# A change to a kernel

A Trainium2 kernel in raw Bass for eight cores. Each change is traced through the code before it is run; then its result is given, and at the end why.

## The inputs

The reference program's inputs, by name, type and shape, before any split over the cores:

~~~text
x: float32 [8, 112, 1024]
ctx_4096: float32 [8, 375, 1024]
L0_attn_W_in: float32 [4096, 1024]
L0_attn_conv_w: float32 [2048, 4]
L0_attn_conv_b: float32 [2048]
L0_attn_W_x: float32 [96, 2048]
L0_attn_W_dt: float32 [2048, 64]
L0_attn_b_dt: float32 [2048]
L0_attn_A_log: float32 [2048, 16]
L0_attn_D: float32 [2048]
L0_attn_W_out: float32 [1024, 2048]
L0_ffn_router_weight: float32 [64, 1024]
L0_ffn_router_bias: float32 [64]
L0_ffn_expert_bias: float32 [64, 1024]
~~~

## The kernel

This version passes the check below.

~~~python
import concourse.bass as bass
from concourse import mybir
from contextlib import ExitStack
F32 = mybir.dt.float32
ALU = mybir.AluOpType
ACT = mybir.ActivationFunctionType
AX = mybir.AxisListType
NCORES = 8
L, H = 112, 1024
DI, NS, R, KC = 2048, 16, 64, 4
SK, E = 375, 64
P = 128
NI, NK = DI // P, H // P
HALF = H // 2
SSM = R + 2 * NS
SC = SK // 3
LN_EPS, RMS_EPS = 1e-5, 1e-6
LOG_EXP = "natural_log_exp_and_others"
GT = 4
NG = NI // GT
ST = 2
NU = 4
SUBS = NI // ST
UPS = NS // NU
UNITS = SUBS * UPS
UPG = UNITS // NG
W = GT * L
RUNS = NU * ST
LAST = UNITS - UPS
GROUPS = SUBS + 1
LAG = 2
DECAYS, DRIVES, STATES = 2, 3, 4
SLOTS = 11
USES = [("x", t) for t in range(NI)] + [("gate", t) for t in range(NI)] + [("out", t) for t in range(NI)]
USE = {what: n for n, what in enumerate(USES)}
CONTEXT_AT = 2 * NI
PIECES = [[(0, 2), (2, 4), (4, 6), (6, 8)], [(0, 4), (4, 8)], [(0, 4), (4, 6), (6, 8)]]
BEFORE = [sum(len(p) for p in PIECES[:k]) for k in range(len(PIECES))]
QUARTER = H // 4
MEAN, VAR, LOGV, RSTD = range(24, 28)
TAKEN = -3.4028234663852886e38
WARM = 5
DT_PARTS = [(0, 2), (2, 4), (4, 8), (8, 12), (12, 16)]
BC_AT = 20
GATE_TILES = {2: [4], 3: [5], 5: [6, 7], 6: [8], 8: [9], 9: [10], 10: [11], 12: [12], 13: [13], 14: [14], 15: [15]}
DT_PE = {0: 1, 3: 2, 8: 3, 13: 4}
OUT_TILES = {17: [0], 18: [1, 2], 19: [3], 21: [4], 22: [5], 23: [6], 25: [7, 8], 26: [9], 27: [10], 29: [11], 31: [12]}
BACK_PE = {5.5: 0, 9.5: 1, 13.5: 2, 18: 3, 22: 4, 25.5: 5, 29.5: 6}
LATE_SUMS = [6, 10, 14, 15, 18, 19, 22, 26, 27, 31]
SOFT_ACT = {0.5: 1, 3.5: 2, 8.5: 3, 13.5: 4}
LOG_ACT = {1: 1, 5.5: 2, 9.5: 3, 15: 4}
GATE_ACT = {1.5: 0, 7: 1, 11.5: 2, 16: 3}
ROWS_ACT = {6: 0, 9.5: 1, 13.5: 2, 17: 3, 21.5: 4, 25.5: 5, 29: 6}
POOL_DRIVES = {1: 3, **{UPS * s: UPS * s + UPS - 1 for s in range(1, SUBS)}}
BY_POOL = sorted(POOL_DRIVES.values())
POOL_PAIRS = sorted({q // UPS for q in BY_POOL})
KMEAN_ACT = {19.5: 0, 20.5: 1, 23.5: 2}
STEP_DVE = {2.5: 1, 7: 2, 12.5: 3, 17: 4}
DRIVE_DVE = {3: 1, 7: 2, 15: 3, 22: 4}
GATE_DVE = {3: 0, 8: 1, 13: 2, 17.5: 3}
GATED_DVE = {7: 0, 11.5: 1, 15: 2, 19: 3, 23: 4, 27: 5, 30.5: 6}
CONST = {"conv_w": (0, NI * KC), "conv_b": (NI * KC, NI), "a_log": (NI * (KC + 1), NI * NS),
         "d_skip": (NI * (KC + 1 + NS), NI)}
NCONST = NI * (KC + 2 + NS)
def decoder_layer(nc, x, ctx, ctx_t, w_in, w_out, w_x, w_dt, consts, means, w_router, b_router, e_bias, out):
    bc_rows = nc.dram_tensor("bc_rows", (NS, 2 * L), F32, kind="Internal").ap()
    kmean_row = nc.dram_tensor("kmean_row", (SK,), F32, kind="Internal").ap()
    with ExitStack() as stack:
        def sb(name, shape):
            return stack.enter_context(nc.sbuf_tensor(name, shape, F32))
        def bank(name, banks=1):
            return stack.enter_context(nc.psum_tensor(name, [P, 512 * banks], F32))
        def sem(name):
            return stack.enter_context(nc.semaphore(name))
        rows = sb("rows", [L, H])
        xn = sb("xn", [L, H])
        xnT = sb("xnT", [P, NK, L])
        xs = sb("xs", [P, NI, L])
        xd = sb("xd", [P, NI, L])
        wr = sb("wr", [P, SLOTS, NK * P])
        wx = sb("wx", [P, NI, SSM])
        wdt = sb("wdt", [R + 1, DI])
        cst = sb("cst", [P, NCONST])
        a_neg = sb("a_neg", [P, NI, NS])
        mean_w = sb("mean_w", [SSM, SSM])
        ident = sb("ident", [P, P])
        ssm = sb("ssm", [SSM, L])
        ssm_sq = sb("ssm_sq", [SSM, L])
        ssm_rs = sb("ssm_rs", [SSM, 2, L])
        ts = sb("ts", [R + 1, L])
        bc = sb("bc", [SSM, L])
        bc_all = sb("bc_all", [P, NS, 2, L])
        b1 = sb("b1", [P, NU, L])
        soft = sb("soft", [P, 3, W])
        gate = sb("gate", [P, 3, W])
        sg = sb("sg", [P, NI, L])
        dt = sb("dt", [P, NI, L])
        u_pool = sb("u_pool", [P, 2, ST, L])
        drv = sb("drv", [P, DRIVES, RUNS, L])
        h = sb("h", [P, STATES, RUNS, L])
        y_t = sb("y_t", [L, 2, ST * P])
        v = sb("v", [P, NI, L])
        kT = sb("kT", [P, NK, SK])
        kv = sb("kv", [SC, 3, H])
        rw = sb("rw", [P, NK, E])
        rb = sb("rb", [P, E])
        eb = sb("eb", [E, H])
        ones = sb("ones", [P, 1])
        kmean = sb("kmean", [SC, 3])
        kmean_all = sb("kmean_all", [P, SK])
        logit = sb("logit", [L, E])
        eps = sb("eps", [P, 2])
        stats = sb("stats", [L, 3, 28])
        e_s = sb("e_s", [L, SK])
        eT = sb("eT", [SC, 3, L])
        sm = sb("sm", [L, 16])
        e_r = sb("e_r", [L, E])
        rest = sb("rest", [L, E])
        w_r = sb("w_r", [L, E])
        rT = sb("rT", [E, L])
        res = sb("res", [L, H])
        def const(name):
            at, n = CONST[name]
            return cst[:, at:at + n]
        cw = const("conv_w").rearrange("p (i k) -> p i k", i=NI)
        cb = const("conv_b")
        dsk = const("d_skip")
        D = [bank("decay0", 2), bank("decay1", 2)]
        U, YB = bank("u"), bank("y")
        M = [bank("shared0"), bank("shared1")]
        DA, DB = [d[:, 0:512] for d in D], [d[:, 512:1024] for d in D]
        decay = [d[:, 0:RUNS * L].rearrange("p (r t) -> p r t", r=RUNS) for d in D]
        u = U[:, 0:W].rearrange("p (j t) -> p j t", j=GT)
        Y = [YB[0:L, 0:ST * P]] * (SUBS - 1) + [YB[0:L, 0:P], DA[0][0:L, 0:P]]
        YT = [YB[:, ST * P:ST * (P + L)]] * (SUBS - 1) + [YB[:, ST * P:ST * P + L], DA[0][:, P:P + L]]
        OUT = M
        XB = [DA[0], DB[0], DA[1], DB[1]]
        XNT = [(M[0], M[1], U, YB), (DA[1], DB[1]), (DA[1], DB[1], YB)]
        SCORE, TURNED = DB[0], DA[0]
        ET = (DA[0], DA[1], DB[1])
        PV = (YB, U, M[0])
        MIX = (M[0], M[1], DA[1], DB[1])
        DT_BANK = (M[0], M[0], M[1], M[0], M[1])
        GATE_BANK = (M[1], M[0], M[1], M[0])
        x_in = [sem("x_in0"), sem("x_in1")]
        const_in, wx_in, wdt_in, mean_in = sem("const_in"), sem("wx_in"), sem("wdt_in"), sem("mean_in")
        w_in_sem = [sem(f"w_in{s}") for s in range(SLOTS)]
        kT_in, kv_in, rw_in, eb_in = sem("kT_in"), sem("kv_in"), sem("rw_in"), sem("eb_in")
        w_used = sem("w_used")
        setup = sem("setup")
        ones_ready = sem("ones_ready")
        decay_zero = sem("decay_zero")
        stat = sem("stat")
        mv_ready, lv_ready, rs_ready, xn_ready = sem("mv_ready"), sem("lv_ready"), sem("rs_ready"), sem("xn_ready")
        xT_full = sem("xT_full")
        xT_ready = sem("xT_ready")
        a_exp, a_ready = sem("a_exp"), sem("a_ready")
        conv_started, conv_step, x_silu = sem("conv_started"), sem("conv_step"), sem("x_silu")
        xd_ready = sem("xd_ready")
        ssm_full, ssm_copied, sq_ready, mean_full = sem("ssm_full"), sem("ssm_copied"), sem("sq_ready"), sem("mean_full")
        ms_log, ms_rs, ts_ready, bc_ready = sem("ms_log"), sem("ms_rs"), sem("ts_ready"), sem("bc_ready")
        b1_full, b1_copied = sem("b1_full"), sem("b1_copied")
        bc_full, bc_copied, bc_stored = sem("bc_full"), sem("bc_copied"), sem("bc_stored")
        bc_in = [sem(f"bc_in{c}") for c in range(1, UPS)]
        z_full, z_abs, z_exp, z_log = sem("z_full"), sem("z_abs"), sem("z_exp"), sem("z_log")
        dt_ready, u_ready = sem("dt_ready"), sem("u_ready")
        g_exp, g_log, g_sig, sg_ready = sem("g_exp"), sem("g_log"), sem("g_sig"), sem("sg_ready")
        pool_input, pool_drive = sem("pool_input"), sem("pool_drive")
        decay_ready, drive_done, scan_done, hc_done = sem("decay_ready"), sem("drive_done"), sem("scan_done"), sem("hc_done")
        summed, y_out, y_turned, v_ready = sem("summed"), sem("y_out"), sem("y_turned"), sem("v_ready")
        out_done = sem("out_done")
        x1_ready, s_full, max_ready, e_ready, rec_ready = (sem(n) for n in ("x1_ready", "s_full", "max_ready", "e_ready", "rec_ready"))
        eT_full, eT_ready, pv_full, x2_ready = (sem(n) for n in ("eT_full", "eT_ready", "pv_full", "x2_ready"))
        l_full, rmax_ready, er_ready, top = (sem(n) for n in ("l_full", "rmax_ready", "er_ready", "top"))
        wr_ready, wT_full, wT_ready, wsum_ready = (sem(n) for n in ("wr_ready", "wT_full", "wT_ready", "wsum_ready"))
        kmean_ready, kmean_stored, kmean_in = sem("kmean_ready"), sem("kmean_stored"), sem("kmean_in")
        kT_centred, wsum_full, rw_centred = sem("kT_centred"), sem("wsum_full"), sem("rw_centred")
        last_hc, l_ready, esum_ready = sem("last_hc"), sem("l_ready"), sem("esum_ready")
        mix_full, res_ready, stored = (sem(n) for n in ("mix_full", "res_ready", "stored"))
        x3_ready = [sem("x3_ready0"), sem("x3_ready1")]
        def dt_part(tile):
            return [first <= tile < end for first, end in DT_PARTS].index(True)
        def part_tiles(part):
            return slice(*DT_PARTS[part])
        def dt_columns(part):
            return (DT_PARTS[part][1] - DT_PARTS[part][0]) * L
        def drives(units):
            return units - len([q for q in BY_POOL if q < units])
        def run_of(q, r):
            if q < LAST:
                return ST * (q // UPS) + r % ST, NU * (q % UPS) + r // ST
            return NI - ST + (q - LAST) // 2, RUNS * ((q - LAST) % 2) + r
        def by_state(q, s):
            n0 = run_of(q, 0)[1]
            if q < LAST:
                return bc_all[:, n0:n0 + NU, s, :].unsqueeze(2).to_broadcast([P, NU, ST, L])
            return bc_all[:, n0:n0 + RUNS, s, :]
        def by_tile(q, pair):
            if q < LAST:
                return pair.unsqueeze(1).to_broadcast([P, NU, ST, L])
            i = run_of(q, 0)[0] % ST
            return pair[:, i:i + 1, :].to_broadcast([P, RUNS, L])
        def shaped(q, runs):
            return runs.rearrange("p (n i) t -> p n i t", i=ST) if q < LAST else runs
        def group(tile):
            return min(tile // ST, SUBS - 1) if tile < NI - 1 else SUBS
        def group_tiles(g):
            return slice(ST * g, ST * (g + 1)) if g < SUBS - 1 else slice(NI - GROUPS + g, NI - GROUPS + g + 1)
        def group_end(g):
            return UPS * (g + 1) if g < SUBS - 1 else UNITS - 2 * (GROUPS - 1 - g)
        def half(t, k):
            return t[:, k * HALF:(k + 1) * HALF]
        def quarter(t, k):
            return t[:, k * QUARTER:(k + 1) * QUARTER]
        block = stack.enter_context(nc.Block())
        @block.sync
        def _(sp):
            def load_tile(n):
                kind, t = USES[n]
                src = {"x": w_in[t], "gate": w_in[(NI + t) % (2 * NI)], "out": w_out[t % NI]}[kind]
                if n >= SLOTS:
                    sp.wait_ge(w_used, n - SLOTS + 1)
                sp.dma_start(wr[:, n % SLOTS, :], src).then_inc(w_in_sem[n % SLOTS], 16)
            for part in range(2):
                sp.dma_start(half(rows, part), half(x, part)).then_inc(x_in[part], 16)
            for n in range(len(USES)):
                load_tile(n)
                if n == NI - 1:
                    sp.dma_start(wx[:, :, :], w_x).then_inc(wx_in, 16)
                    sp.dma_start(wdt[:, :], w_dt).then_inc(wdt_in, 16)
                if n == BC_AT:
                    sp.wait_ge(bc_ready, 1)
                    sp.dma_start(bc_rows.rearrange("n (s t) -> (n s) t", s=2), bc[R:SSM, :]).then_inc(bc_stored, 16)
                    sp.wait_ge(bc_stored, 16)
                    for c in range(1, UPS):
                        part = bc_rows[c * NU:(c + 1) * NU, :].rearrange("n f -> (n f)")
                        sp.dma_start(bc_all[:, c * NU:(c + 1) * NU, :, :].rearrange("p n s t -> p (n s t)"),
                                     part.partition_broadcast(P)).then_inc(bc_in[c - 1], 16)
                if n == CONTEXT_AT:
                    sp.dma_start(kv[:, :, :], ctx.rearrange("(c p) n -> p c n", p=SC)).then_inc(kv_in, 16)
                    sp.dma_start(kT[:, :, :], ctx_t).then_inc(kT_in, 16)
                    sp.dma_start(rw[:, :, :], w_router).then_inc(rw_in, 16)
                    sp.dma_start(rb[:, :], b_router[0, :].partition_broadcast(P)).then_inc(rw_in, 16)
                    sp.dma_start(eb[:, :], e_bias).then_inc(eb_in, 16)
            sp.wait_ge(kmean_ready, 3)
            sp.dma_start(kmean_row.rearrange("(p c) -> p c", p=SC), kmean[:, :]).then_inc(kmean_stored, 16)
            sp.wait_ge(kmean_stored, 16)
            sp.dma_start(kmean_all[:, :], kmean_row.partition_broadcast(P)).then_inc(kmean_in, 16)
            sp.wait_ge(res_ready, 2)
            sp.dma_start(half(out, 0), half(res, 0)).then_inc(stored, 16)
            sp.wait_ge(res_ready, 4)
            sp.dma_start(quarter(out, 3), quarter(res, 3)).then_inc(stored, 16)
            sp.wait_ge(stored, 48)
        @block.gpsimd
        def _(pool):
            pool.memset(ident[:, :], 0.0).then_inc(setup, 1)
            pool.memset(eps[:, 0:1], LN_EPS)
            pool.memset(eps[:, 1:2], RMS_EPS).then_inc(setup, 1)
            pool.wait_ge(setup, 2)
            pool.affine_select(out=ident[:, :], in_=ident[:, :], compare_op=ALU.not_equal, fill=1.0, base=0,
                               pattern=[[-1, P]], channel_multiplier=1).then_inc(setup, 1)
            def skip(g):
                pool.wait_ge(x_silu, GT * (g + 1))
                tiles = slice(GT * g, GT * (g + 1))
                d = dsk[:, tiles].unsqueeze(2).to_broadcast([P, GT, L])
                pool.tensor_tensor(xd[:, tiles, :], xs[:, tiles, :], d, ALU.mult).then_inc(xd_ready, 1)
            pool.wait_ge(const_in, 16)
            for g in range(NG):
                skip(g)
            pool.wait_ge(xd_ready, NG)
            def pool_inputs(s):
                at = POOL_PAIRS.index(s)
                pool.wait_ge(dt_ready, dt_part(ST * s) + 1)
                if at >= 2:
                    pool.wait_ge(pool_drive, len([q for q in BY_POOL if q // UPS <= POOL_PAIRS[at - 2]]))
                tiles = slice(ST * s, ST * (s + 1))
                pool.tensor_tensor(u_pool[:, at % 2, :, :], dt[:, tiles, :], xs[:, tiles, :], ALU.mult).then_inc(pool_input, 1)
            def drive(q):
                at = POOL_PAIRS.index(q // UPS)
                if q < UPS:
                    pool.wait_ge(bc_in[q - 1], 16)
                pool.wait_ge(pool_input, at + 1)
                pool.wait_ge(scan_done, q - DRIVES + 1)
                pool.tensor_tensor(shaped(q, drv[:, q % DRIVES, :, :]), by_tile(q, u_pool[:, at % 2, :, :]),
                                   by_state(q, 0), ALU.mult).then_inc(pool_drive, 1)
            for q in range(UNITS - 1):
                if q in POOL_DRIVES and BY_POOL.index(POOL_DRIVES[q]) == len([d for d in BY_POOL if d // UPS < POOL_DRIVES[q] // UPS]):
                    pool_inputs(POOL_DRIVES[q] // UPS)
                if q == 0:
                    pool.wait_ge(bc_copied, 2)
                elif q < UPS:
                    pool.wait_ge(bc_in[q - 1], 16)
                pool.wait_ge(scan_done, q + 1)
                hc = shaped(q, h[:, q % STATES, :, :])
                pool.tensor_tensor(hc, hc, by_state(q, 1), ALU.mult).then_inc(hc_done, 1)
                if q in POOL_DRIVES:
                    drive(POOL_DRIVES[q])
            pool.wait_ge(kT_in, 16)
            pool.wait_ge(kmean_in, 16)
            for k in range(NK):
                keys = kT[:, k, :].rearrange("q (c p) -> q c p", p=SC)
                pool.tensor_tensor(keys, keys, kmean_all[:, :].rearrange("q (p c) -> q c p", p=SC), ALU.add).then_inc(kT_centred, 1)
        @block.scalar
        def _(act):
            def norm_scale(k):
                act.wait_ge(mv_ready, k + 1)
                act.activation(stats[:, k, LOGV:LOGV + 1], stats[:, k, VAR:VAR + 1], ACT.Ln, bias=eps[0:L, 0:1]).then_inc(lv_ready, 1)
                act.wait_ge(lv_ready, k + 1)
                act.activation(stats[:, k, RSTD:RSTD + 1], stats[:, k, LOGV:LOGV + 1], ACT.Exp, scale=-0.5).then_inc(rs_ready, 1)
            def norm_columns(k):
                for p, (a, b) in enumerate(PIECES[k]):
                    act.wait_ge(xT_full, BEFORE[k] + p + 1)
                    act.copy(xnT[:, a:b, :], XNT[k][p][:, 0:(b - a) * L]
                             .rearrange("p (k t) -> p k t", k=b - a)).then_inc(xT_ready, 1)
            act.preload_act_table_set(LOG_EXP)
            act.wait_ge(x_in[0], 16)
            act.dma_start(cst[:, :], consts).then_inc(const_in, 16)
            act.dma_start(mean_w[:, :], means).then_inc(mean_in, 16)
            act.wait_ge(setup, 3)
            norm_scale(0)
            norm_columns(0)
            act.wait_ge(const_in, 16)
            act.activation(a_neg[:, :, :].rearrange("p i n -> p (i n)"), const("a_log"), ACT.Exp).then_inc(a_exp, 1)
            def silu(i):
                act.wait_ge(conv_step, (KC - 1) * (i + 1))
                act.activation(xs[:, i, :], xs[:, i, :], ACT.Silu).then_inc(x_silu, 1)
            for i in range(NI):
                act.wait_ge(w_used, USE[("x", i)] + 1)
                act.activation(xs[:, i, :], XB[i % 4][:, 0:L], ACT.Identity, bias=cb[:, i:i + 1],
                               scale=cw[:, i, KC - 1:KC]).then_inc(conv_started, 1)
                if i:
                    silu(i - 1)
            silu(NI - 1)
            act.preload_act_table_set(LOG_EXP)
            act.wait_ge(mean_full, 1)
            act.activation(ssm_rs[:, 0, :], M[0][0:SSM, 0:L], ACT.Ln, bias=eps[0:SSM, 1:2]).then_inc(ms_log, 1)
            act.wait_ge(ms_log, 1)
            act.activation(ssm_rs[:, 1, :], ssm_rs[:, 0, :], ACT.Exp, scale=-0.5).then_inc(ms_rs, 1)
            def soft_abs(p):
                act.wait_ge(z_full, p + 1)
                act.activation(soft[:, 0, 0:dt_columns(p)], DT_BANK[p][:, 0:dt_columns(p)], ACT.Abs).then_inc(z_abs, 1)
            def soft_exp(p):
                act.wait_ge(z_abs, p + 1)
                act.activation(soft[:, 1, 0:dt_columns(p)], soft[:, 0, 0:dt_columns(p)], ACT.Exp, scale=-1.0).then_inc(z_exp, 1)
            def soft_log(p):
                act.wait_ge(z_exp, p + 1)
                if p:
                    act.wait_ge(dt_ready, p)
                act.activation(soft[:, 2, 0:dt_columns(p)], soft[:, 1, 0:dt_columns(p)], ACT.Ln, bias=1.0).then_inc(z_log, 1)
            def gate_exp(g):
                act.wait_ge(w_used, USE[("gate", GT * g + GT - 1)] + 1)
                act.activation(gate[:, 0, :], GATE_BANK[g][:, 0:W], ACT.Exp, scale=-1.0).then_inc(g_exp, 1)
            def gate_log(g):
                act.wait_ge(g_exp, g + 1)
                act.activation(gate[:, 1, :], gate[:, 0, :], ACT.Ln, bias=1.0).then_inc(g_log, 1)
            def gate_sigmoid(g):
                act.wait_ge(g_log, g + 1)
                if g:
                    act.wait_ge(sg_ready, g)
                act.activation(gate[:, 2, :], gate[:, 1, :], ACT.Exp, scale=-1.0).then_inc(g_sig, 1)
            def bc_copy(s):
                act.wait_ge(bc_full, s + 1)
                act.copy(bc_all[:, 0:NU, s, :], YB[:, 0:NU * L].rearrange("p (n t) -> p n t", n=NU)).then_inc(bc_copied, 1)
            def decays(q, parts):
                for r in parts:
                    tile, n = run_of(q, r)
                    if r == 0:
                        act.wait_ge(dt_ready, dt_part(tile) + 1)
                        if q >= DECAYS:
                            act.wait_ge(scan_done, q - DECAYS + 1)
                    ins = act.activation(decay[q % DECAYS][:, r, 1:L], dt[:, tile, 1:L], ACT.Exp,
                                         scale=a_neg[:, tile, n:n + 1])
                    if r == RUNS - 1:
                        ins.then_inc(decay_ready, 1)
            def y_rows(g):
                act.wait_ge(summed, group_end(g))
                if g >= 2:
                    act.wait_ge(y_turned, g - 1)
                act.copy(y_t[:, g % 2, 0:Y[g].shape[1]], Y[g]).then_inc(y_out, 1)
            def context_mean(c):
                if c == 0:
                    act.wait_ge(kv_in, 16)
                    act.wait_ge(dt_ready, len(DT_PARTS))
                else:
                    act.wait_ge(kmean_ready, c)
                act.activation(soft[0:SC, :, :].rearrange("p s t -> p (s t)")[:, 0:H], kv[:, c, :], ACT.Identity,
                               scale=-1.0 / H, accum_out=kmean[:, c:c + 1]).then_inc(kmean_ready, 1)
            def beside(q):
                if q in ROWS_ACT:
                    y_rows(ROWS_ACT[q])
                if q in SOFT_ACT:
                    soft_abs(SOFT_ACT[q])
                    soft_exp(SOFT_ACT[q])
                if q in LOG_ACT:
                    soft_log(LOG_ACT[q])
                if q in GATE_ACT:
                    gate_exp(GATE_ACT[q])
                    gate_log(GATE_ACT[q])
                    gate_sigmoid(GATE_ACT[q])
                if q in KMEAN_ACT:
                    context_mean(KMEAN_ACT[q])
            soft_abs(0)
            soft_exp(0)
            soft_log(0)
            bc_copy(0)
            act.wait_ge(decay_zero, 1)
            act.wait_ge(a_ready, 1)
            decays(0, range(RUNS))
            bc_copy(1)
            act.wait_ge(decay_zero, 2)
            for q in range(UNITS):
                if q < UNITS - 1:
                    decays(q + 1, range(RUNS // 2))
                beside(q)
                if q < UNITS - 1:
                    decays(q + 1, range(RUNS // 2, RUNS))
                beside(q + 0.5)
            y_rows(GROUPS - 2)
            y_rows(GROUPS - 1)
            norm_columns(1)
            norm_scale(1)
            act.wait_ge(max_ready, 1)
            for n, (a, b) in enumerate(((0, SC), (SC, SK))):
                act.activation(e_s[:, a:b], SCORE[0:L, a:b], ACT.Exp, bias=sm[:, 0:1],
                               scale=stats[:, 1, RSTD:RSTD + 1], accum_out=sm[:, 10 + n:11 + n]).then_inc(e_ready, 1)
            norm_columns(2)
            norm_scale(2)
            act.wait_ge(rmax_ready, 1)
            act.activation(e_r[:, :], logit[:, :], ACT.Exp, bias=sm[:, 3:4], accum_out=sm[:, 4:5]).then_inc(er_ready, 1)
            act.wait_ge(wT_full, 1)
            act.copy(rT[:, :], TURNED[0:E, 0:L]).then_inc(wT_ready, 1)
            act.wait_ge(wsum_ready, 4)
            act.activation(half(xn, 1), half(rows, 1), ACT.Identity, bias=sm[:, 9:10], scale=sm[:, 8:9]).then_inc(x3_ready[1], 1)
            act.wait_ge(res_ready, 3)
            act.dma_start(quarter(out, 2), quarter(res, 2)).then_inc(stored, 16)
        @block.tensor
        def _(pe):
            def turn(o, i, start=True, stop=True):
                k = i.shape[0]
                return pe.matmul(o, lhsT=i, rhs=ident[0:k, 0:k], start=start, stop=stop, is_transpose=True)
            def rows_turn(k, src, ready, p):
                pe.wait_ge(ready, p + 1)
                a, b = PIECES[k][p]
                for j in range(a, b):
                    last = turn(XNT[k][p][:, (j - a) * L:(j - a + 1) * L], src[:, j * P:(j + 1) * P])
                last.then_inc(xT_full, 1)
            def weights(what):
                n = USE[what]
                pe.wait_ge(w_in_sem[n % SLOTS], 16 * (n // SLOTS + 1))
                return wr[:, n % SLOTS, :]
            def project(what, o, ks=range(NK)):
                w = weights(what) if ks[0] == 0 else wr[:, USE[what] % SLOTS, :]
                for k in ks:
                    last = pe.matmul(o, lhsT=w[:, k * P:(k + 1) * P], rhs=xnT[:, k, :], start=(k == 0), stop=(k == NK - 1))
                if ks[-1] == NK - 1:
                    last.then_inc(w_used, 1)
            def x_tile(i, ks=range(NK)):
                if i >= 4 and ks[0] == 0:
                    pe.wait_ge(conv_step, (KC - 1) * (i - 3))
                project(("x", i), XB[i % 4][:, 0:L], ks)
            def ssm_tile(i):
                pe.wait_ge(x_silu, i + 1)
                last = pe.matmul(YB[0:SSM, 0:L], lhsT=wx[:, i, :], rhs=xs[:, i, :], start=(i == 0), stop=(i == NI - 1))
                if i == NI - 1:
                    last.then_inc(ssm_full, 1)
            def gate_tile(t, ks=range(NK)):
                g, j = t // GT, t % GT
                if j == 0 and ks[0] == 0:
                    if g:
                        pe.wait_ge(dt_ready, g + 1)
                project(("gate", t), GATE_BANK[g][:, j * L:(j + 1) * L], ks)
            def dt_tiles(p):
                if p == 1:
                    pe.wait_ge(dt_ready, 1)
                if p >= 2:
                    pe.wait_ge(sg_ready, p - 1)
                for j, t in enumerate(range(*DT_PARTS[p])):
                    last = pe.matmul(DT_BANK[p][:, j * L:(j + 1) * L], lhsT=wdt[:, t * P:(t + 1) * P], rhs=ts[:, :],
                                     start=True, stop=True)
                last.then_inc(z_full, 1)
            def broadcast(s, first, o):
                for n in range(NU):
                    row = R + 2 * (first + n) + s
                    last = pe.matmul(o[:, n * L:(n + 1) * L], lhsT=ident[R:SSM, row:row + 1].to_broadcast([2 * NS, P]),
                                     rhs=bc[R:SSM, :], start=True, stop=True)
                return last
            def sum_states(q):
                tile = run_of(q, 0)[0]
                g = group(tile)
                first = q == (group_end(g - 1) if g else 0)
                if q == 0:
                    pe.wait_ge(bc_copied, 2)
                if first:
                    if 0 < g < GROUPS - 1:
                        pe.wait_ge(v_ready, g)
                    tiles = range(*group_tiles(g).indices(NI))
                    pe.wait_ge(xd_ready, tile // GT + 1)
                    if g == GROUPS - 1:
                        pe.wait_ge(hc_done, q + 1)
                    for i, t in enumerate(tiles):
                        turn(Y[g][:, i * P:(i + 1) * P], xd[:, t, :], start=(i == 0), stop=False)
                if q < UNITS - 1:
                    pe.wait_ge(hc_done, q + 1)
                for r in range(RUNS):
                    if q == UNITS - 1 and r % (RUNS // 2) == 0:
                        pe.wait_ge(last_hc, r // (RUNS // 2) + 1)
                    i = r % ST if q < LAST else 0
                    last = turn(Y[g][:, i * P:(i + 1) * P], h[:, q % STATES, r, :], start=False,
                                stop=(q + 1 == group_end(g) and r == RUNS - 1))
                last.then_inc(summed, 1)
            def y_back(g):
                pe.wait_ge(y_out, g + 1)
                for i in range(Y[g].shape[1] // P):
                    last = turn(YT[g][:, i * L:(i + 1) * L], y_t[:, g % 2, i * P:(i + 1) * P])
                last.then_inc(y_turned, 1)
            def out_tile(t, parts=range(2)):
                if t == 0:
                    pe.wait_ge(sg_ready, NG)
                    pe.wait_ge(dt_ready, len(DT_PARTS))
                w = weights(("out", t))
                pe.wait_ge(v_ready, group(t) + 1)
                for k in parts:
                    last = pe.matmul(OUT[k][0:L, :], lhsT=v[:, t, :], rhs=w[:, k * HALF:(k + 1) * HALF],
                                     start=(t == 0), stop=(t == NI - 1))
                    if t == NI - 1:
                        last.then_inc(out_done, 1)
                if t < NI - ST and k == 1:
                    last.then_inc(w_used, 1)
            def router_sums():
                pe.wait_ge(rw_in, 32)
                for k in range(NK):
                    last = pe.matmul(OUT[1][:, 0:E], lhsT=ones[:, :].to_broadcast([P, P]), rhs=rw[:, k, :],
                                     start=(k == 0), stop=(k == NK - 1))
                last.then_inc(wsum_full, 1)
            def keep_warm(count, o):
                for _ in range(count):
                    pe.matmul(o[:, 0:P], lhsT=ident[:, :], rhs=ident[:, :], start=True, stop=True)
            pe.wait_ge(setup, 3)
            keep_warm(14, YB)
            rows_turn(0, xn, xn_ready, 0)
            for p, (a, b) in enumerate(PIECES[0]):
                if p + 1 < len(PIECES[0]):
                    rows_turn(0, xn, xn_ready, p + 1)
                pe.wait_ge(xT_ready, p + 1)
                x_tile(0, range(a, b))
            for i in range(1, NI):
                x_tile(i)
            pe.wait_ge(wx_in, 16)
            for i in range(NI):
                ssm_tile(i)
            gate_tile(0, range(0, 3))
            pe.wait_ge(mean_in, 16)
            pe.wait_ge(sq_ready, 1)
            pe.matmul(M[0][0:SSM, 0:L], lhsT=mean_w[:, :], rhs=ssm_sq[:, :], start=True, stop=True).then_inc(mean_full, 1)
            gate_tile(0, range(3, 7))
            pe.wait_ge(wdt_in, 16)
            pe.wait_ge(ones_ready, 2)
            pe.wait_ge(ts_ready, 1)
            dt_tiles(0)
            pe.wait_ge(bc_ready, 1)
            broadcast(0, 0, YB).then_inc(bc_full, 1)
            broadcast(0, NU, DA[1]).then_inc(b1_full, 1)
            pe.wait_ge(bc_copied, 1)
            broadcast(1, 0, YB).then_inc(bc_full, 1)
            gate_tile(0, range(7, 8))
            gate_tile(1)
            gate_tile(2)
            for q in range(UNITS):
                if q in DT_PE:
                    dt_tiles(DT_PE[q])
                if q == 0:
                    gate_tile(3)
                if q >= LAG and q not in LATE_SUMS:
                    sum_states(q - LAG)
                if q in BACK_PE:
                    y_back(BACK_PE[q])
                for t in GATE_TILES.get(q, []):
                    gate_tile(t)
                for t in OUT_TILES.get(q, []):
                    out_tile(t)
                if q + 0.5 in BACK_PE:
                    y_back(BACK_PE[q + 0.5])
                if q in LATE_SUMS:
                    sum_states(q - LAG)
            out_tile(NI - 3, [0])
            y_back(GROUPS - 2)
            out_tile(NI - 3, [1])
            sum_states(UNITS - 2)
            sum_states(UNITS - 1)
            out_tile(NI - 2, [0])
            y_back(GROUPS - 1)
            out_tile(NI - 2, [1])
            out_tile(NI - 1, [0])
            rows_turn(1, rows, x1_ready, 0)
            out_tile(NI - 1, [1])
            for p, (a, b) in enumerate(PIECES[1]):
                pe.wait_ge(xT_ready, BEFORE[1] + p + 1)
                for k in range(a, b):
                    pe.wait_ge(kT_centred, k + 1)
                    last = pe.matmul(SCORE[0:L, 0:SK], lhsT=xnT[:, k, :], rhs=kT[:, k, :], start=(k == 0), stop=(k == NK - 1))
                    if k == 1:
                        rows_turn(1, rows, x1_ready, 1)
            last.then_inc(s_full, 1)
            router_sums()
            for c in range(3):
                pe.wait_ge(e_ready, min(c, 1) + 1)
                turn(ET[c][0:SC, 0:L], e_s[:, c * SC:(c + 1) * SC]).then_inc(eT_full, 1)
            for p, (at, n) in enumerate(((0, HALF), (HALF, QUARTER), (HALF + QUARTER, QUARTER))):
                for c in range(3):
                    if p == 2 and c == 0:
                        rows_turn(2, rows, x2_ready, 0)
                    pe.wait_ge(eT_ready, c + 1)
                    last = pe.matmul(PV[p][0:L, 0:n], lhsT=eT[:, c, :], rhs=kv[:, c, at:at + n],
                                     start=(c == 0), stop=(c == 2))
                last.then_inc(pv_full, 1)
            pe.wait_ge(rw_centred, 1)
            rows_turn(2, rows, x2_ready, 1)
            for p, (a, b) in enumerate(PIECES[2]):
                pe.wait_ge(xT_ready, BEFORE[2] + p + 1)
                for k in range(a, b):
                    if k == 2:
                        rows_turn(2, rows, x2_ready, 2)
                    last = pe.matmul(SCORE[0:L, 0:E], lhsT=xnT[:, k, :], rhs=rw[:, k, :], start=(k == 0), stop=(k == NK - 1))
            last.then_inc(l_full, 1)
            keep_warm(WARM, YB)
            pe.wait_ge(wr_ready, 1)
            turn(TURNED[0:E, 0:L], w_r[:, :]).then_inc(wT_full, 1)
            pe.wait_ge(wT_ready, 1)
            pe.wait_ge(eb_in, 16)
            for p in range(4):
                pe.matmul(MIX[p][0:L, 0:QUARTER], lhsT=rT[:, :], rhs=quarter(eb, p),
                          start=True, stop=True).then_inc(mix_full, 1)
        @block.vector
        def _(dve):
            def moments(k, p, columns):
                dve.bn_stats(stats[:, k, 6 * p:6 * p + 6], columns).then_inc(stat, 1)
            def norm_stats(k, pieces, total):
                dve.wait_ge(stat, total)
                dve.bn_aggr(stats[:, k, MEAN:VAR + 1], stats[:, k, 0:6 * pieces]).then_inc(mv_ready, 1)
            dve.memset(ts[R:R + 1, :], 1.0).then_inc(ones_ready, 1)
            dve.memset(ones[:, :], 1.0).then_inc(ones_ready, 1)
            for part in range(2):
                dve.wait_ge(x_in[part], 16)
                moments(0, part, half(rows, part))
            norm_stats(0, 2, 2)
            dve.wait_ge(rs_ready, 1)
            for p in range(4):
                dve.tensor_scalar(quarter(xn, p), quarter(rows, p), stats[:, 0, MEAN:MEAN + 1], stats[:, 0, RSTD:RSTD + 1],
                                  ALU.subtract, ALU.mult).then_inc(xn_ready, 1)
            dve.wait_ge(a_exp, 1)
            dve.tensor_scalar(a_neg[:, :, :], a_neg[:, :, :], -1.0, None, ALU.mult).then_inc(a_ready, 1)
            dve.wait_ge(const_in, 16)
            for i in range(NI):
                dve.wait_ge(conv_started, i + 1)
                for back in range(1, KC):
                    if back > 1:
                        dve.wait_ge(conv_step, (KC - 1) * i + back - 1)
                    dve.scalar_tensor_tensor(xs[:, i, back:L], XB[i % 4][:, 0:L - back],
                                             cw[:, i, KC - 1 - back:KC - back], xs[:, i, back:L],
                                             ALU.mult, ALU.add).then_inc(conv_step, 1)
            dve.wait_ge(conv_step, (KC - 1) * NI)
            def restart(s):
                dve.memset(decay[s][:, :, 0:1], 0.0).then_inc(decay_zero, 1)
            restart(0)
            dve.wait_ge(ssm_full, 1)
            dve.tensor_copy(ssm[:, :], YB[0:SSM, 0:L]).then_inc(ssm_copied, 1)
            dve.wait_ge(ssm_copied, 1)
            dve.tensor_tensor(ssm_sq[:, :], ssm[:, :], ssm[:, :], ALU.mult).then_inc(sq_ready, 1)
            dve.wait_ge(ms_rs, 1)
            dve.tensor_tensor(ts[0:R, :], ssm[0:R, :], ssm_rs[0:R, 1, :], ALU.mult).then_inc(ts_ready, 1)
            dve.tensor_tensor(bc[R:SSM, :], ssm[R:SSM, :], ssm_rs[R:SSM, 1, :], ALU.mult).then_inc(bc_ready, 1)
            def step_sizes(p):
                o = dt[:, part_tiles(p), :].rearrange("p i t -> p (i t)")
                dve.wait_ge(z_log, p + 1)
                dve.scalar_tensor_tensor(o, DT_BANK[p][:, 0:dt_columns(p)], 0.0, soft[:, 2, 0:dt_columns(p)],
                                         ALU.max, ALU.add).then_inc(dt_ready, 1)
            def drive_inputs(p):
                first, end = DT_PARTS[p]
                j = first % GT
                dve.wait_ge(dt_ready, p + 1)
                if first // GT:
                    dve.wait_ge(drive_done, drives(UPG * (first // GT)))
                dve.tensor_tensor(u[:, j:j + end - first, :], dt[:, part_tiles(p), :], xs[:, part_tiles(p), :],
                                  ALU.mult).then_inc(u_ready, 1)
            def silu_gate(g):
                dve.wait_ge(g_sig, g + 1)
                dve.tensor_tensor(sg[:, GT * g:GT * (g + 1), :].rearrange("p i t -> p (i t)"), GATE_BANK[g][:, 0:W],
                                  gate[:, 2, :], ALU.mult).then_inc(sg_ready, 1)
            def gated(g):
                tiles = group_tiles(g)
                dve.wait_ge(y_turned, g + 1)
                dve.wait_ge(sg_ready, tiles.start // GT + 1)
                dve.tensor_tensor(v[:, tiles, :].rearrange("p i t -> p (i t)"), YT[g],
                                  sg[:, tiles, :].rearrange("p i t -> p (i t)"), ALU.mult).then_inc(v_ready, 1)
            def drive(q):
                sub = q // UPS
                p = dt_part(ST * sub)
                dve.wait_ge(u_ready, p + 1)
                if q == 0:
                    dve.wait_ge(bc_copied, 1)
                elif q == 1:
                    dve.wait_ge(b1_copied, 1)
                elif q < UPS:
                    dve.wait_ge(bc_in[q - 1], 16)
                if q >= DRIVES:
                    dve.wait_ge(scan_done, q - DRIVES + 1)
                i0 = ST * (sub % 2)
                b_n = b1[:, :, :].unsqueeze(2).to_broadcast([P, NU, ST, L]) if q == 1 else by_state(q, 0)
                dve.tensor_tensor(shaped(q, drv[:, q % DRIVES, :, :]), by_tile(q, u[:, i0:i0 + ST, :]), b_n,
                                  ALU.mult).then_inc(drive_done, 1)
            def scan(q):
                dve.wait_ge(decay_ready, q + 1)
                if q in BY_POOL:
                    dve.wait_ge(pool_drive, BY_POOL.index(q) + 1)
                else:
                    dve.wait_ge(drive_done, drives(q + 1))
                if q >= STATES:
                    dve.wait_ge(summed, q - STATES + 1)
                dve.tensor_tensor_scan(h[:, q % STATES, :, :].rearrange("p r t -> p (r t)"),
                                       D[q % DECAYS][:, 0:RUNS * L],
                                       drv[:, q % DRIVES, :, :].rearrange("p r t -> p (r t)"),
                                       0.0, ALU.mult, ALU.add).then_inc(scan_done, 1)
            def beside(q):
                if q in STEP_DVE:
                    step_sizes(STEP_DVE[q])
                if q in DRIVE_DVE:
                    drive_inputs(DRIVE_DVE[q])
                if q in GATE_DVE:
                    silu_gate(GATE_DVE[q])
                if q in GATED_DVE:
                    gated(GATED_DVE[q])
            step_sizes(0)
            drive_inputs(0)
            drive(0)
            dve.wait_ge(b1_full, 1)
            dve.tensor_copy(b1[:, :, :].rearrange("p n t -> p (n t)"), DA[1][:, 0:NU * L]).then_inc(b1_copied, 1)
            dve.wait_ge(b1_copied, 1)
            restart(1)
            for q in range(UNITS):
                beside(q)
                if UPS - 1 <= q < UNITS - 1 and q + 1 not in BY_POOL:
                    drive(q + 1)
                beside(q + 0.5)
                scan(q)
                if q < UPS - 1 and q + 1 not in BY_POOL:
                    drive(q + 1)
                if q == UNITS - 1:
                    dve.wait_ge(scan_done, UNITS)
                    for a, b in ((0, RUNS // 2), (RUNS // 2, RUNS)):
                        hc = h[:, q % STATES, a:b, :]
                        dve.tensor_tensor(hc, hc, by_state(q, 1)[:, a:b, :], ALU.mult).then_inc(last_hc, 1)
            gated(GROUPS - 2)
            gated(GROUPS - 1)
            for part in range(2):
                dve.wait_ge(out_done, part + 1)
                dve.tensor_tensor(half(rows, part), half(rows, part), OUT[part][0:L, :], ALU.add).then_inc(x1_ready, 1)
            for part in range(2):
                dve.wait_ge(x1_ready, part + 1)
                moments(1, part, half(rows, part))
            norm_stats(1, 2, 4)
            dve.wait_ge(s_full, 1)
            dve.reduce_max(sm[:, 7:8], SCORE[0:L, 0:SK], AX.X, negate=True).then_inc(top, 1)
            dve.wait_ge(top, 1)
            dve.wait_ge(rs_ready, 2)
            dve.tensor_tensor(sm[:, 0:1], sm[:, 7:8], stats[:, 1, RSTD:RSTD + 1], ALU.mult).then_inc(max_ready, 1)
            for c in range(3):
                dve.wait_ge(eT_full, c + 1)
                dve.tensor_copy(eT[:, c, :], ET[c][0:SC, 0:L]).then_inc(eT_ready, 1)
            dve.wait_ge(e_ready, 2)
            dve.tensor_tensor(sm[:, 1:2], sm[:, 10:11], sm[:, 11:12], ALU.add).then_inc(esum_ready, 1)
            dve.wait_ge(esum_ready, 1)
            dve.reciprocal(sm[:, 2:3], sm[:, 1:2]).then_inc(rec_ready, 1)
            dve.wait_ge(wsum_full, 1)
            dve.scalar_tensor_tensor(rw[:, :, :], OUT[1][:, 0:E].unsqueeze(1).to_broadcast([P, NK, E]), -1.0 / H, rw[:, :, :],
                                     ALU.mult, ALU.add).then_inc(rw_centred, 1)
            dve.wait_ge(rec_ready, 1)
            for p, (at, n) in enumerate(((0, HALF), (HALF, QUARTER), (HALF + QUARTER, QUARTER))):
                dve.wait_ge(pv_full, p + 1)
                dve.scalar_tensor_tensor(rows[:, at:at + n], PV[p][0:L, 0:n], sm[:, 2:3],
                                         rows[:, at:at + n], ALU.mult, ALU.add).then_inc(x2_ready, 1)
                dve.wait_ge(x2_ready, p + 1)
                for m in range(at // QUARTER, (at + n) // QUARTER):
                    moments(2, m, quarter(rows, m))
            norm_stats(2, 4, 8)
            dve.wait_ge(l_full, 1)
            dve.wait_ge(rs_ready, 3)
            dve.scalar_tensor_tensor(logit[:, :], SCORE[0:L, 0:E], stats[:, 2, RSTD:RSTD + 1], rb[0:L, :],
                                     ALU.mult, ALU.add).then_inc(l_ready, 1)
            dve.wait_ge(l_ready, 1)
            dve.max(sm[:, 8:16], logit[:, :]).then_inc(top, 1)
            dve.wait_ge(top, 2)
            dve.tensor_scalar(sm[:, 3:4], sm[:, 8:9], -1.0, None, ALU.mult).then_inc(rmax_ready, 1)
            dve.match_replace(rest[:, :], sm[:, 8:16], logit[:, :], TAKEN).then_inc(top, 1)
            dve.wait_ge(top, 3)
            dve.wait_ge(er_ready, 1)
            dve.scalar_tensor_tensor(w_r[:, :], rest[:, :], TAKEN, e_r[:, :], ALU.is_equal, ALU.mult).then_inc(wr_ready, 1)
            dve.reciprocal(sm[:, 5:6], sm[:, 4:5]).then_inc(top, 1)
            dve.wait_ge(wr_ready, 1)
            dve.reduce_sum(sm[:, 7:8], w_r[:, :], AX.X).then_inc(wsum_ready, 1)
            dve.wait_ge(wsum_ready, 1)
            dve.wait_ge(top, 4)
            dve.tensor_scalar(sm[:, 6:7], sm[:, 7:8], sm[:, 5:6], stats[:, 2, RSTD:RSTD + 1], ALU.mult, ALU.mult).then_inc(wsum_ready, 1)
            dve.wait_ge(wsum_ready, 2)
            dve.tensor_scalar(sm[:, 8:9], sm[:, 6:7], 1.0, None, ALU.add).then_inc(wsum_ready, 1)
            dve.tensor_scalar(sm[:, 9:10], sm[:, 6:7], stats[:, 2, MEAN:MEAN + 1], -1.0, ALU.mult, ALU.mult).then_inc(wsum_ready, 1)
            dve.wait_ge(wsum_ready, 4)
            dve.tensor_scalar(half(xn, 0), half(rows, 0), sm[:, 8:9], sm[:, 9:10], ALU.mult, ALU.add).then_inc(x3_ready[0], 1)
            for p in range(4):
                dve.wait_ge(x3_ready[p // 2], 1)
                dve.wait_ge(mix_full, p + 1)
                dve.scalar_tensor_tensor(quarter(res, p), MIX[p][0:L, 0:QUARTER], sm[:, 5:6], quarter(xn, p),
                                         ALU.mult, ALU.add).then_inc(res_ready, 1)
def kernel(**inputs):
    import numpy as np
    import concourse.bacc as bacc
    from concourse.bass_utils import run_bass_kernel_spmd
    a = {k: np.asarray(v) for k, v in inputs.items()}
    def channels(w):
        return w.reshape(NI, P, -1).transpose(1, 0, 2).reshape(P, -1)
    rows = np.concatenate([np.arange(R), R + np.arange(2 * NS).reshape(2, NS).T.reshape(-1)])
    shared = {
        "w_in": a["L0_attn_W_in"].reshape(2 * NI, P, NK, P).transpose(0, 3, 2, 1).reshape(2 * NI, P, NK * P),
        "w_out": a["L0_attn_W_out"].T.reshape(NI, P, H),
        "w_x": a["L0_attn_W_x"][rows].reshape(SSM, NI, P).transpose(2, 1, 0),
        "w_dt": np.concatenate([a["L0_attn_W_dt"].T, a["L0_attn_b_dt"].reshape(1, DI)], 0),
        "consts": np.concatenate([channels(a["L0_attn_conv_w"]), channels(a["L0_attn_conv_b"]),
                                  channels(a["L0_attn_A_log"]), channels(a["L0_attn_D"])], 1),
        "means": np.kron(np.ones((SSM // 2, SSM // 2)), np.eye(2)).astype(np.float32) / NS,
        "w_router": a["L0_ffn_router_weight"].reshape(E, NK, P).transpose(2, 1, 0),
        "b_router": a["L0_ffn_router_bias"].reshape(1, E),
        "e_bias": a["L0_ffn_expert_bias"],
    }
    shared["means"][:R, :], shared["means"][:, :R] = 0.0, 0.0
    shared["means"][:R, :R] = 1.0 / R
    shared = {k: np.ascontiguousarray(w) for k, w in shared.items()}
    ctx_t = a["ctx_4096"].reshape(NCORES, SK, NK, P).transpose(0, 3, 2, 1)
    in_maps = [{"x": np.ascontiguousarray(a["x"][c]), "ctx": np.ascontiguousarray(a["ctx_4096"][c]),
                "ctx_t": np.ascontiguousarray(ctx_t[c]), **shared} for c in range(NCORES)]
    nc = bacc.Bacc("TRN2", target_bir_lowering=False, num_devices=NCORES)
    order = ("x", "ctx", "ctx_t", "w_in", "w_out", "w_x", "w_dt", "consts", "means", "w_router", "b_router", "e_bias")
    args = [nc.dram_tensor(k, in_maps[0][k].shape, F32, kind="ExternalInput").ap() for k in order]
    args.append(nc.dram_tensor("out", (L, H), F32, kind="ExternalOutput").ap())
    decoder_layer(nc, *args)
    r = run_bass_kernel_spmd(nc, in_maps, core_ids=list(range(NCORES)))
    return np.stack([r.results[c]["out"] for c in range(NCORES)])
~~~

## The check

Each version is built for the chip and then run in the instruction-level simulator with its race detector on. The run must end, and the outputs must be finite and agree with the reference within bounds. A version can fail by a data race, a semaphore race, a deadlock, NaN or inf, wrong values, a read of memory that it has not written, or a refusal by the build. The simulator fills memory that was never written with NaN and refuses most reads of bytes that still belong to an earlier tile.

## Change 1, to the kernel above

~~~diff
--- before.py
+++ after.py
@@ -332,6 +332,8 @@
                     silu(i - 1)
             silu(NI - 1)
             act.preload_act_table_set(LOG_EXP)
+            act.wait_ge(ssm_full, 1)
+            act.activation(ssm_sq[:, :], YB[0:SSM, 0:L], ACT.Square).then_inc(sq_ready, 1)
             act.wait_ge(mean_full, 1)
             act.activation(ssm_rs[:, 0, :], M[0][0:SSM, 0:L], ACT.Ln, bias=eps[0:SSM, 1:2]).then_inc(ms_log, 1)
             act.wait_ge(ms_log, 1)
@@ -665,7 +667,6 @@
             dve.wait_ge(ssm_full, 1)
             dve.tensor_copy(ssm[:, :], YB[0:SSM, 0:L]).then_inc(ssm_copied, 1)
             dve.wait_ge(ssm_copied, 1)
-            dve.tensor_tensor(ssm_sq[:, :], ssm[:, :], ssm[:, :], ALU.mult).then_inc(sq_ready, 1)
             dve.wait_ge(ms_rs, 1)
             dve.tensor_tensor(ts[0:R, :], ssm[0:R, :], ssm_rs[0:R, 1, :], ALU.mult).then_inc(ts_ready, 1)
             dve.tensor_tensor(bc[R:SSM, :], ssm[R:SSM, :], ssm_rs[R:SSM, 1, :], ALU.mult).then_inc(bc_ready, 1)
~~~

### Trace

1. The diff in order.
 - Hunk 1, scalar queue, after `act.preload_act_table_set(LOG_EXP)`: adds `act.wait_ge(ssm_full, 1)` and an `ACT.Square` that reads `YB[0:SSM, 0:L]`, writes `ssm_sq` and increments `sq_ready`. SSM = 64 + 32 = 96, L = 112.
 - Hunk 2, vector queue: removes the `ssm_sq = ssm * ssm` product and its `sq_ready` increment. The copy of YB to `ssm` and `wait_ge(ssm_copied, 1)` remain.

2. Is the new operand legal? ScalarE may read PSUM in fp32. Input and output are both 96 partitions by 112 columns, from partition 0. `ssm_sq` is `[SSM, L]` in SBUF, so the shapes match. 448 bytes per partition lie inside one 2 KiB bank. No allocation changes.

3. Who writes YB before the read? `ssm_tile(i)` runs 16 matmuls into `YB[0:SSM, 0:L]`, start at i = 0 and stop at i = 15. Only i = 15 carries `last.then_inc(ssm_full, 1)`. Matmuls complete in program order, so both readers that wait for `ssm_full` >= 1 see the finished sum. Earlier `keep_warm` and XNT contents are overwritten.

4. Does `sq_ready` still count properly? It had one increment from VectorE and now has one from ScalarE. Its only wait is PE's `pe.wait_ge(sq_ready, 1)`, before the `mean_w` matmul reads `ssm_sq`. Value 0 goes to 1, and no second producer exists. The matmul therefore reads written bytes.

5. Can the queues form a cycle? ScalarE reaches the new wait after `silu(15)`, so `x_silu` is already to reach 16 without it. PE needs that, `wx_in`, and then emits `ssm_full`. Square gives `sq_ready`, PE gives `mean_full`, ScalarE gives `ms_log` and `ms_rs`, and VectorE continues. Before the Square, ScalarE waits on nothing that comes after it. No cycle.

6. Is YB overwritten while Square reads it? The next PE write there is `broadcast(0, 0, YB)` after `bc_ready` >= 1. The chain Square → `sq_ready` → mean matmul → `mean_full` → `ms_log` → `ms_rs` → `bc_ready` closes it for ScalarE. For VectorE's copy, `wait_ge(ssm_copied, 1)` precedes the instruction that raises `bc_ready`. Both write-after-read edges hold.

7. Are values or the table at risk? The squared sum is the same fp32 data that the copy would have squared. The Trainium skill's ScalarE page puts the Square budget at 1 ULP and says the compiler back end places a load before an activation that needs one. `ACT.Silu` already follows a LOG_EXP preload with no preload of its own. A further switch would only cost time.

8. What orders the two readers of YB? VectorE: `dve.wait_ge(ssm_full, 1)` then `tensor_copy(ssm, YB[0:SSM, 0:L])`. ScalarE: `act.wait_ge(ssm_full, 1)` then Square on the same bytes. Both start from the same increment. ScalarE never waits for `ssm_copied`; VectorE's copy never waits for `sq_ready`. The removed product ran after the copy and read SBUF only, so before the change YB had one reader here.

9. Does a pair of reads matter? The Trainium skill's PSUM page says ScalarE-read against VectorE-read on one bank and quadrant raises `PSUM_COLLISION` and mostly returns wrong data. Partitions 0 to 95 cover three shared quadrants. The table reload after `silu(15)` may delay Square beyond the short copy, yet a delay is no ordering.

10. Do neighbouring places keep such pairs apart? In the convolution, VectorE waits for `conv_started` before the bank ScalarE read. `step_sizes` waits for `z_log` after `soft_abs`; `silu_gate` waits for `g_sig` after `gate_exp`. In YB, the next `y_rows` follows sums that waited for `v_ready`. Those are ordered by semaphores; the new pair is not.

11. Weighing: data, counts, overwrites and liveness close. The remaining fault is the unordered ScalarE and VectorE access to the YB bank. Whether it is reported depends on the detector treating two reads in one PSUM bank as a conflict, and on timing if it does so only by overlap. The forecast is a PSUM bank conflict between the Square and the copy, with a pass as the main alternative.

Verdict before the run: it fails with a data race (chance of passing: 42 in 100).

### Result

The version failed with a data race.

~~~text
PsumBankConflict: PSUM bank conflict (core 0): Activation READ(y) and the earlier DVE READ(y) both use PSUM bank 5, partitions 0-31, and nothing orders them: the earlier instruction is DVE instruction #60 and engine Activation is only synchronized with DVE instructions through #58.
Prior Instruction I-1885 : DVE TensorCopy wait:S[ssm_full]>=1 out=[dt.float32@ssm_set:[[112, 96], [1, 112]]] in=[dt.float32@y_set:[[512, 96], [1, 112]]]  update:S[ssm_copied]++1
Current Instruction I-390 : ACT Activation wait:S[ssm_full]>=1 out=[dt.float32@ssm_sq_set:[[112, 96], [1, 112]]] in=[dt.float32@y_set:[[512, 96], [1, 112]], 0, 1, 0] func=ActivationFunctionType.Square  update:S[sq_ready]++1
~~~

## Trying a fix

Steps 8 and 9 found this fault. The message names the pair in bank 5: the copy is DVE instruction #60, and Activation is synchronized only through #58. The Square must wait for `ssm_copied`, which keeps its PSUM source and the shortened vector queue.

~~~diff
--- before.py
+++ after.py
@@ -333,5 +333,5 @@
             silu(NI - 1)
             act.preload_act_table_set(LOG_EXP)
-            act.wait_ge(ssm_full, 1)
+            act.wait_ge(ssm_copied, 1)
             act.activation(ssm_sq[:, :], YB[0:SSM, 0:L], ACT.Square).then_inc(sq_ready, 1)
             act.wait_ge(mean_full, 1)
~~~

The copy raises `ssm_copied` on completion, so the Square follows it, and through the copy's own wait for `ssm_full` it also follows the PE sum. The copy needs nothing from the Square, so no cycle arises, and the count of 1 is unchanged. The later YB broadcast stays behind `bc_ready`. The remaining risks are a detector that does not carry the PE order through VectorE and a fault hidden so far in Square's values; both seem small. Chance of passing: 95 in 100.

The patched version passed the check.

The run confirms that one wait on `ssm_copied` orders the two YB reads for the detector; the patched version was not run on a chip. The patch cures the fault and keeps the Square on ScalarE with its PSUM source. It gives up the chance for the Square to start before the copy ends. Another place to mend is the Square's input: reading `ssm` behind the same wait would leave YB one reader.

## Why change 1 failed

Two engines may not access one bank and quadrant at once, reads included; the rule is in the message and in the Trainium skill's PSUM page. Before the change VectorE alone read YB here, and the squaring product read `ssm` in SBUF. A run on a chip would be harmed if the two reads overlap. Whether table loading keeps them apart is not run, and no line of the failing version enforces it.

The trace in hindsight. Steps 8 and 9 decided it, and both hold. Step 11 left open whether the detector treats two unordered reads as a conflict; the message settles that it does. Recounts agree: 96 partitions are three quadrants, of which the message names partitions 0-31, and 112 columns are 448 bytes. Step 9's possible delay from the table load was a guess about timing, and it rightly counted for no ordering. The patched version passed, so no second fault showed.

To carry over. When a change gives an engine a new access to PSUM, a read or a write, check every other engine's access to that bank and quadrant, reads included, for an order between the two through semaphores, direct or through a chain; a shared start signal orders neither against the other.
